# A change to a kernel

A Trainium2 kernel in raw Bass. Each change is traced through the code before it is run; then its result is given, and at the end why.

## The inputs

From the reference program:

~~~python
kernel_name = 'mk_cond_resid_d4_seqx_r8_13f0e5'
~~~

The reference program's inputs, by name, type and shape:

~~~text
x: float32 [64, 32, 512]
itok_B_2_6: int32 [64]
itok_B_0_15: int32 [64]
itok_B_0_7: int32 [64]
L0_cond_W_gate: float32 [1376, 512]
L0_cond_W_up: float32 [1376, 512]
L0_cond_W_down: float32 [512, 1376]
L0_cond_A_gate: float32 [1, 16, 16, 512]
L0_cond_B_gate: float32 [1, 16, 1376, 16]
L0_cond_A_up: float32 [1, 16, 16, 512]
L0_cond_B_up: float32 [1, 16, 1376, 16]
L0_cond_A_down: float32 [1, 16, 16, 1376]
L0_cond_B_down: float32 [1, 16, 512, 16]
L1_cond_weights: float32 [16, 32, 32]
L2_cond_W: float32 [512, 512]
L2_cond_Wr: float32 [8, 512]
L2_cond_A: float32 [8, 16, 512]
L2_cond_B: float32 [8, 512, 16]
L3_cond_weights: float32 [16, 32, 32]
~~~

## The kernel

This version passes the check below. Parts that the changes do not touch are left out, as marked.

~~~python
from contextlib import ExitStack
import numpy as np
import concourse.bass as bass
from concourse import mybir
F32 = mybir.dt.float32
F32R = mybir.dt.float32r
I32 = mybir.dt.int32
U32 = mybir.dt.uint32
ALU = mybir.AluOpType
ACT = mybir.ActivationFunctionType
AX_X = mybir.AxisListType.X
P = 128
BATCHES, CH, H = 64, 32, 512
F = 1376
RANK = 16
ADAPTERS = 16
CONDS = 16
EXPERTS = 8
LORA_SCALE = 0.5
LANG_BIAS = 5.0
SCALING = 2.0
ROWS = BATCHES * CH
HC = H // P
NT = ROWS // P
TB = P // CH
TR = TB * RANK
FC = -(-F // P)
CHUNKS = [(1024, F), (0, 512), (512, 1024)]
NC = len(CHUNKS)
STEPS = NT * NC
AW = 2 * TR
GATE0 = CHUNKS[0][1] - CHUNKS[0][0]
GATE0_PITCH = AW + GATE0 + AW
HALF = H // 2
AD_HALF = TR // 2
D_COLS = HALF + AD_HALF
A_GU = HC * 2 * RANK
A_WORDS = A_GU + FC * RANK
W13_FIRST = 8
BD = 6
H_HALF = EXPERTS * RANK // 2
L2_WIDTH = (HALF + H_HALF, HALF + H_HALF + EXPERTS)
L2_COLS = sum(L2_WIDTH)
def cw(f):
    return min(P, F - f * P)
def width(n):
    return CHUNKS[n][1] - CHUNKS[n][0]
def pieces_of(n):
    return range(CHUNKS[n][0] // P, -(-CHUNKS[n][1] // P))
CONST_COLS = {}
def const_array():
    p = np.arange(P)
    blocks = {
        "ident": np.eye(P),
        "scale_ch": LORA_SCALE * (p[:, None] // CH == np.arange(TB)[None, :]),
        "is_rank": p[:, None] // RANK % TB == np.arange(TB)[None, :],
        "is_ch": p[:, None] // CH == np.arange(TB)[None, :],
        "row_rank": (p % RANK)[:, None],
        "row_ch": (p % CH)[:, None],
        "row": p[:, None],
        "iota": np.broadcast_to(np.arange(EXPERTS), (P, EXPERTS)),
# ... lines 62 to 67 left out
CONSTS = const_array()
ORDER = [(0, 0), (0, 1), (1, 0), (0, 2), (1, 1), (1, 2)] + [(i, n) for i in range(2, NT) for n in range(NC)]
FREE = 6
def step_of(i, n):
    return ORDER.index((i, n))
def slot(s):
    return (0, 1, 2, 0, 1, 0)[s] if s < FREE else (s + 1) % 2
def slot_before(s):
    return max((k for k in range(s) if slot(k) == slot(s)), default=None)
def down_no(s):
    i, n = ORDER[s]
    return i * NC + n
def gu_done(i):
    return step_of(i, NC - 1) + 1
def x_pieces(i):
    return [(0, HC // 2), (HC // 2, HC)] if i == 0 else [(0, HC)]
def wgu_items(n, m):
    return [("wgu", n, m, c) for c in range(HC)]
def wd_items(n):
    return [("wd", f) for f in pieces_of(n)]
def first_items():
    w = wgu_items(0, 0)
    return [("x", 0, 0), w[0], w[1], ("x", 0, 1), w[2], w[3]] + wgu_items(0, 1) + [("x", 1, 0)]
def plain_loads(s):
    if s < 0:
        return (first_items() + wgu_items(1, 0) + wgu_items(1, 1) + wgu_items(2, 0) + wd_items(0) + wgu_items(2, 1)
                + wd_items(1) + wd_items(2))
    if s == 4:
        return [("x", 2, 0)]
    i, n = ORDER[s]
    return [("x", i + 1, 0)] if n == 0 and 2 <= i < NT - 1 else []
def a_items(i):
    return [("a", i, b) for b in range(TB)]
def gathers(s):
    if s < FREE:
        return {-1: a_items(0) + [("b", 0), ("b", 1)] + a_items(1),
                0: [("b", 2)],
                1: [("b", 3)],
                2: [("bd", 0), ("b", 4)],
                3: [("b", 5)] + a_items(2),
                4: [("b", 6)],
                5: [("bd", 1)]}[s]
    i, n = ORDER[s]
    out = []
    if s + 1 < STEPS:
        out.append(("b", s + 1))
    if n < 2 and i + 1 < NT:
        out += [("a", i + 1, b) for b in range(n * TB // 2, (n + 1) * TB // 2)]
    if n == 2:
        out.append(("bd", i))
    if 0 <= s - W13_FIRST < NT:
        out.append(("w13", s - W13_FIRST))
    return out
def lane_jobs(s):
    if s <= FREE:
        w2u = wgu_items(2, 1)
        return {-1: first_items() + [("at", 0)],
                0: wgu_items(1, 0) + [("tm", 0), ("b", 0), ("t", 0)] + wgu_items(1, 1) + [("b", 1), ("gate", 0)],
                1: [("at", 1)] + wgu_items(2, 0) + [("gate", 1), ("tm", 1), ("adt", 0), w2u[0], ("t", 1)] + w2u[1:],
                2: [("b", 2), ("adt", 1)] + wd_items(0) + [("act", 0), ("b", 3), ("gate", 2)],
                3: [("gate", 3)] + wd_items(1) + [("act", 1), ("b", 4)],
                4: [("gate", 4), ("bd", 0)] + wd_items(2) + [("act", 2), ("b", 5), ("x", 2, 0)],
                5: [("tdm", 0), ("td", 0), ("act", 3), ("x1", 0), ("at", 2), ("gate", 5), ("b", 6)],
                6: [("act", 4), ("tm", 2), ("act", 5), ("t", 2), ("adt", 2), ("bd", 1), ("tdm", 1), ("gate", 6),
                    ("b", 7)]}[s]
    i, n = divmod(s, NC)
    jobs = []
    if n == 0:
        if i < NT:
            jobs.append(("tm", i))
        jobs.append(("act", s - 1))
        if i < NT:
            jobs += [("t", i), ("bd", i - 1), ("tdm", i - 1), ("gate", s), ("b", s + 1)]
        else:
            jobs += [("bd", i - 1), ("tdm", i - 1), ("td", i - 1), ("x1", i - 1)]
    elif n == 1:
        jobs += [("td", i - 1), ("act", s - 1), ("x1", i - 1)]
        if i + 1 < NT:
            jobs.append(("x", i + 1, 0))
        jobs += [("gate", s), ("b", s + 1)]
    else:
        jobs.append(("act", s - 1))
        if i + 1 < NT:
            jobs.append(("at", i + 1))
        jobs.append(("gate", s))
        if i + 1 < NT:
            jobs += [("b", s + 1), ("adt", i + 1)]
    return jobs
NO_SPLIT = ("gate", "tm", "tdm", "x1")
def bass_conditioned_residual_chain(nc, x_t, x_rows, it_lora, it_cond, it_lang, wgu, wd, a_all, b_d,
                                    w13, w2ra_t, b2, consts, *rest):
    b_gu, (out,) = rest[:NC], rest[NC:]
    splits = [j for s in range(-1, STEPS + 1) for j in lane_jobs(s) if j[0] not in NO_SPLIT]
    split_no = {j: n + 1 for n, j in enumerate(splits)}
    with ExitStack() as ctx:
        def sb(name, shape, dt=F32, stack=ctx):
            return stack.enter_context(nc.sbuf_tensor(name, [P, *shape], dt))
        def ps(name, shape, stack=ctx):
            return stack.enter_context(nc.psum_tensor(name, [P, *shape], F32))
        def sb_raw(name, shape, stack=ctx):
            with nc.sbuf_tensor(name + "_raw", [P, *shape], F32) as raw:
                pass
            return sb(name, shape, F32R, stack), raw
        def sem(name):
            return ctx.enter_context(nc.semaphore(name))
        const_sb = sb("const_sb", [CONSTS.shape[1]])
        itok = sb("itok", [3, BATCHES], I32)
        sel = sb("sel", [3, NT])
        warm = sb("warm", [1])
        idx_batch = sb("idx_batch", [BATCHES], U32)
        idx_rank = sb("idx_rank", [NT], U32)
        idx_ch = sb("idx_ch", [NT], U32)
        w13_raw = sb("w13_raw", [NT, 2 * CH])
        x_scratch = nc.dram_tensor("x_after_l0", [ROWS, H], F32, kind="Internal").ap()
        def const(name):
            a, b = CONST_COLS[name]
            return const_sb[:, a:b]
        ident = const("ident")
        mem_a = ExitStack()
        a_raw = sb("a_raw", [TB, A_WORDS], F32, mem_a)
        xt0, xt0_raw = sb_raw("xt0", [2, HC, P], mem_a)
        wg0_sb, wg0_raw = sb_raw("wg0_sb", [2, HC, GATE0_PITCH], mem_a)
        wu0_sb, wu0_raw = sb_raw("wu0_sb", [2, HC, GATE0], mem_a)
        w1_sb, w1_raw = sb_raw("w1_sb", [2, 2, HC, width(1)], mem_a)
        w2_sb, w2_raw = sb_raw("w2_sb", [2, 2, HC, width(2)], mem_a)
        xt1, xt1_raw = sb_raw("xt1", [2, HC, P], mem_a)
        xt, xt_raw = (xt0, xt1), (xt0_raw, xt1_raw)
        wd_sb, wd_raw = sb_raw("wd_sb", [FC, 2, 2, AD_HALF + HALF + AD_HALF], mem_a)
        act = sb("act", [2, H], F32, mem_a)
        with nc.sbuf_tensor("a_raw1", [P, TB, A_WORDS], F32) as a_raw1:
            pass
        act_hl = sb("act_hl", [2, 2, HC, P], F32R, mem_a)
        b_sel, b_raw = sb_raw("b_sel", [2, 2, 2 * H], mem_a)
        t_m = sb("t_m", [2, 2, TR], F32, mem_a)
        t_hl = sb("t_hl", [2, 2, P], F32R, mem_a)
        picked = t_m[:, 0, 0, :]
        td = sb("td", [2, TR], F32, mem_a)
        td_hl = sb("td_hl", [P], F32R, mem_a)
        bd_hl, bd_hl_raw = sb_raw("bd_hl", [2, H], mem_a)
        x_res = sb("x_res", [2, H], F32, mem_a)
        mem_a.close()
        banks_a = ExitStack()
        gu_ps = {i: [ps(f"gu_ps{i}_{m}", [H], banks_a) for m in range(2)] for i in (1, 0)}
        down_ps = ps("down_ps", [2, H], banks_a)
        act_t = ps("act_t", [HC, P], banks_a)
        t_ps = ps("t_ps", [HC, P], banks_a)
        banks_a.close()
        x1 = sb("x1", [2, H])
        route = sb("route", [2, 64])
        w2ra_hl, w2ra_raw = sb_raw("w2ra_hl", [2, HC, L2_COLS])
        x2 = sb("x2", [3, H])
        bd_raw = sb("bd_raw", [2, 2, P])
        lang5 = sb("lang5", [NT, EXPERTS])
        order = sb("order", [2, EXPERTS], U32)
        x1_hl = sb("x1_hl", [2, 2, H], F32R)
        bd13_hl = sb("bd13_hl", [BD, 2, 2, P], F32R)
        b2_hl, b2_raw = sb_raw("b2_hl", [2, H])
        hg = sb("hg", [2, P])
        hgt_hl = sb("hgt_hl", [2, 2, P], F32R)
        x2t_hl = sb("x2t_hl", [2, 2, HC, P], F32R)
        x3 = sb("x3", [3, H])
        x3_hl = sb("x3_hl", [2, 2, H], F32R)
        y = sb("y", [2, H])
        l1_ps = ps("l1_ps", [H])
        x2t_ps = ps("x2t_ps", [HC, P])
        l2_ps = [ps(f"l2_ps{i}", [2, H]) for i in range(2)]
        hgt_ps = ps("hgt_ps", [H])
        l3_ps = ps("l3_ps", [H])
        def pieces(t):
            return [(0, H)] if t < NT - 1 else [(0, HALF), (HALF, H)]
        def l3_of(t, n):
            a, b = pieces(t)[n]
            return (l3_ps if t < NT - 1 else (l1_ps, hgt_ps)[n])[:, a:b]
        def halves(v, a, b):
            return v[:, a:b].rearrange("p (j n) -> p j n", n=HALF)
        def base_of(t, a, b):
            return l2_ps[t % 2][:, a // HALF:b // HALF, 0:HALF]
        def logits_of(t):
            at = L2_WIDTH[0]
            return l2_ps[t % 2][:, 1, at:at + EXPERTS]
        def h_of(t):
            return l2_ps[t % 2][:, :, HALF:HALF + H_HALF].rearrange("p j (e r) -> p j e r", r=RANK)
# ... lines 250 to 264 left out
        s_tm = sem("s_tm")
        s_tt = sem("s_tt")
        s_gu = sem("s_gu")
        s_silu = sem("s_silu")
        s_mul = sem("s_mul")
        s_actt = sem("s_actt")
        s_hi = sem("s_hi")
        s_lo = sem("s_lo")
        s_d = sem("s_d")
        s_tdm = sem("s_tdm")
        s_tdt = sem("s_tdt")
        s_dl = sem("s_dl")
        s_x1 = sem("s_x1")
        s_w = [sem(f"s_w{c}") for c in range(HC + 1)]
        s_w13 = sem("s_w13")
        s_x1in = [sem(f"s_x1in{i}") for i in range(2)]
        s_whi = sem("s_whi")
        s_wlo = sem("s_wlo")
        s_lang = sem("s_lang")
        s_bd = sem("s_bd")
        s_bdhi = sem("s_bdhi")
        s_bdlo = sem("s_bdlo")
        s_x1hi = sem("s_x1hi")
        s_x1lo = sem("s_x1lo")
        s_l1 = sem("s_l1")
        s_x2 = sem("s_x2")
        s_x2t = sem("s_x2t")
        s_x2thi = sem("s_x2thi")
        s_x2tlo = sem("s_x2tlo")
# ... lines 294 to 305 left out
        s_x3lo = sem("s_x3lo")
        s_l3 = sem("s_l3")
        s_y = sem("s_y")
        s_out = [sem(f"s_out{i}") for i in range(2)]
# ... lines 310 to 317 left out
        def gate_moving(i, n, c):
            if n or i < 2:
                return wgu_parts(n, 0, c)[1:]
            at = i % 2 * AW
            return [wg0_sb[:, part, c, at:at + AW + GATE0] for part in range(2)]
        def a_slot(i):
            return slice(0, AW) if i % 2 == 0 else slice(AW + GATE0, GATE0_PITCH)
        def bank(s, m):
            return gu_ps[slot(s)][m][:] if slot(s) < 2 else down_ps[:, m, :]
        def gate_of(s):
            i, n = ORDER[s]
            at = AW if n == 0 and i % 2 == 0 else 0
            return bank(s, 0)[:, at:at + width(n)]
        def up_of(s):
            return bank(s, 1)[:, 0:width(ORDER[s][1])]
        def t_of(i):
            at = 0 if i % 2 == 0 else GATE0
            return bank(step_of(i, 0), 0)[:, at:at + AW]
        def act_of(s):
            w = width(ORDER[s][1])
            return act[:, slot(s), 0:w] if slot(s) < 2 else x_res[:, 1, 0:w]
        def base_cols(i):
            at = (1 - i % 2) * AD_HALF
            return down_ps[:, :, at:at + HALF]
        def td_of(i):
            at = i % 2 * HALF
            return down_ps[:, :, at:at + AD_HALF]
# ... lines 345 to 375 left out
        def a_of(job):
            kind, i = job
            raw = a_raw1 if i == 1 else a_raw
            if kind == "at":
                return [(raw[:, :, 0:A_GU].rearrange("p b (c w) -> p c b w", c=HC),
                         *[wg0_sb[:, part, :, a_slot(i)].rearrange("p c (b w) -> p c b w", b=TB)
                           for part in range(2)])]
            out = []
            for half in range(2):
                first = half * TB // 2
                cols = slice(0, AD_HALF) if i % 2 == 0 else slice(AD_HALF + HALF, 2 * AD_HALF + HALF)
                out.append((raw[:, first:first + TB // 2, A_GU:].rearrange("p b (c r) -> p c b r", r=RANK),
                            *[wd_sb[:, :, part, half, cols].rearrange("p c (b r) -> p c b r", r=RANK)
                              for part in range(2)]))
            return out
        def w2_parts(n):
            if n < HC:
                return w2ra_raw[:, 1, n, :], w2ra_hl[:, 0, n, :], w2ra_hl[:, 1, n, :]
            return b2_raw[:, 1, :], b2_hl[:, 0, :], b2_hl[:, 1, :]
        def s_lo_of(job):
            return split_no[job]
        def chunk_done(n):
            return STEPS - NC + n + 1
        block = ctx.enter_context(nc.Block())
        @block.sync
        def _(sp):
            def store_tile(i):
                sp.wait_ge(s_x1, i + 1)
                sp.dma_start(x_scratch[i * P:(i + 1) * P, :], x_res[:, i % 2, :]).then_inc(s_xout[i % 2], 16)
            def load(it):
                kind = it[0]
# ... lines 407 to 411 left out
                elif kind == "wd":
                    src = wd[it[1] * P:it[1] * P + cw(it[1]), :].rearrange("p (j n) -> p j n", n=HALF)
                else:
                    _, i, h = it
                    if i >= 2:
                        sp.wait_ge(s_gu, gu_done(i - 2))
                    a, b = x_pieces(i)[h]
                    src = x_t[:, i, a * P:b * P].rearrange("p (c n) -> p c n", n=P)
                sp.dma_start(dst, src).then_inc(landing(it)[0], 16)
            def load_tile(t):
                sp.wait_ge(s_xout[t % 2], 16 * (t // 2 + 1))
                if t >= 2:
                    sp.wait_ge(s_x2, t - 1)
                sp.dma_start(x1[:, t % 2, :], x_scratch[t * P:(t + 1) * P, :]).then_inc(s_x1in[t % 2], 16)
            sp.dma_start(const_sb[:], consts).then_inc(s_const, 16)
            for s in range(-1, STEPS):
                for it in plain_loads(s):
                    load(it)
                if s == 0:
                    sp.dma_start(itok[:, 1, :], it_cond.partition_broadcast(P)).then_inc(s_const2, 16)
                    sp.dma_start(itok[:, 2, :], it_lang.partition_broadcast(P)).then_inc(s_const2, 16)
                if s == STEPS - 3:
                    sp.wait_ge(s_lo, s_lo_of(("adt", NT - 1)))
                    load_tile(0)
                    load_tile(1)
                if s == STEPS - 2:
                    sp.wait_ge(s_gu, chunk_done(0))
                    for c in range(HC):
                        sp.dma_start(w2_parts(c)[0], w2ra_t[c * P:(c + 1) * P, :]).then_inc(s_w[c], 16)
                if s == STEPS - 1:
                    sp.wait_ge(s_gu, chunk_done(1))
                    sp.dma_start(w2_parts(HC)[0], b2).then_inc(s_w[HC], 16)
                if s == 4:
                    sp.dma_start(x_res[:, 0, :], x_rows[0:P, :]).then_inc(s_xin[0], 16)
                if s == 5:
                    store_tile(0)
                    sp.wait_ge(s_actt, down_no(2) + 1)
                    sp.dma_start(x_res[:, 1, :], x_rows[P:2 * P, :]).then_inc(s_xin[1], 16)
                if s >= FREE:
                    i, n = ORDER[s]
                    if n == 1:
                        store_tile(i - 1)
                    if n == 2:
                        sp.wait_ge(s_xout[i % 2], 16 * (i // 2))
                        sp.dma_start(x_res[:, i % 2, :], x_rows[i * P:(i + 1) * P, :]).then_inc(s_xin[i % 2], 16)
            load_tile(2)
            load_tile(3)
            store_tile(NT - 1)
            for t in range(4, NT + 5):
                if t < NT:
                    load_tile(t)
                if t >= 5:
                    u = t - 5
                    for n, (a, b) in enumerate(pieces(u)):
                        sp.wait_ge(s_y, u + n + 1)
                        sp.dma_start(out[u * P:(u + 1) * P, a:b], y[:, u % 2, a:b]).then_inc(s_out[u % 2], 16)
            for i in range(2):
                sp.wait_ge(s_out[i], 16 * sum(len(pieces(t)) for t in range(i, NT, 2)))
        @block.gpsimd
        def _(pool):
            def gather(dst, table, idx, s):
                nc.gpsimd.indirect_dma_start(
                    out=dst, out_offset=None, in_=table,
                    in_offset=bass.IndirectOffsetOnAxis(ap=idx, axis=0)).then_inc(s, 16)
            def gather_item(it):
                kind = it[0]
                if kind == "a":
                    _, i, b = it
                    if b == 0 and i == 0:
                        pool.wait_ge(s_idx, IDX_BATCH)
                    elif b == 0 and i >= 2:
                        pool.wait_ge(s_lo, s_lo_of(("adt", 0 if i == 2 else i - 1)))
                    at = i * TB + b
                    dst, landed = (a_raw1, s_a1_in) if i == 1 else (a_raw, s_a_in)
                    gather(dst[:, b, :], a_all, idx_batch[:, at:at + 1], landed)
                elif kind == "b":
                    s = it[1]
                    if s == 0:
                        pool.wait_ge(s_idx, IDX_RANK)
                    if s >= 2:
                        pool.wait_ge(s_gu, s - 1)
                    i, n = ORDER[s]
                    gather(parts(it)[0], b_gu[n], idx_rank[:, i:i + 1], landing(it)[0])
                elif kind == "bd":
                    i = it[1]
                    if i >= 1:
                        pool.wait_ge(s_dl, i)
                    gather(parts(it)[0], b_d, idx_rank[:, i:i + 1], landing(it)[0])
                else:
                    t = it[1]
                    if t == 0:
                        pool.wait_ge(s_idx, N_IDX)
                    gather(w13_raw[:, t, :], w13, idx_ch[:, t:t + 1], s_w13)
            def block_diagonals(t):
                if t >= 2:
                    pool.wait_ge(s_bdlo, t - 1)
                if t == 0:
                    pool.wait_ge(s_gu, chunk_done(0))
                    pool.wait_ge(s_w13, 16 * NT)
                for m in range(2):
                    ins = pool.tensor_tensor(
                        bd_raw[:, t % 2, m, :].rearrange("p (b d) -> p b d", b=TB),
                        w13_raw[:, t, m * CH:(m + 1) * CH].unsqueeze(1).to_broadcast([P, TB, CH]),
                        const("is_ch").unsqueeze(2).to_broadcast([P, TB, CH]), ALU.mult)
                ins.then_inc(s_bd, 1)
            def lows(t):
                pool.wait_ge(s_bdhi, t + 1)
                pool.tensor_tensor(bd13_hl[:, t % BD, 1, :, :], bd_raw[:, t % 2, :, :],
                                   bd13_hl[:, t % BD, 0, :, :].bitcast(F32), ALU.subtract).then_inc(s_bdlo, 1)
                pool.wait_ge(s_x1hi, t + 1)
                pool.tensor_tensor(x1_hl[:, t % 2, 1, :], x1[:, t % 2, :],
                                   x1_hl[:, t % 2, 0, :].bitcast(F32), ALU.subtract).then_inc(s_x1lo, 1)
            def low_x3(t):
                pool.wait_ge(s_x3hi, t + 1)
                pool.tensor_tensor(x3_hl[:, t % 2, 1, :], x3[:, t % 3, :],
                                   x3_hl[:, t % 2, 0, :].bitcast(F32), ALU.subtract).then_inc(s_x3lo, 1)
            for s in range(-1, STEPS):
                for job in gathers(s):
                    gather_item(job)
                if s == STEPS - 2:
                    block_diagonals(0)
                    block_diagonals(1)
                if s == STEPS - 1:
                    lows(0)
                    lows(1)
            block_diagonals(2)
            lows(2)
            for t in range(3, NT + 4):
                if t < NT:
                    block_diagonals(t)
                if 4 <= t < NT + 3:
                    low_x3(t - 4)
                if t < NT:
                    lows(t)
        @block.scalar
        def _(sc):
            sc.dma_start(itok[:, 0, :], it_lora.partition_broadcast(P)).then_inc(s_const, 16)
            sc.wait_ge(s_warm, 1)
            sc.activation(warm[:], warm[:], ACT.Silu)
            def hi(out_, in_):
                sc.copy(out_, in_).then_inc(s_hi, 1)
            def hi_all(operands):
                for raw, h, _ in operands:
                    ins = sc.copy(h, raw)
                ins.then_inc(s_hi, 1)
            def job_hi(job):
                kind = job[0]
                if kind in ("x1", "tm", "tdm"):
                    return
                if kind == "gate":
                    s = job[1]
                    sc.wait_ge(s_gu, s + 1)
                    if slot_before(s) is not None:
                        sc.wait_ge(s_actt, down_no(slot_before(s)) + 1)
                    sc.activation(act_of(s), gate_of(s), ACT.Silu).then_inc(s_silu, 1)
                elif kind == "act":
                    d = job[1]
                    sc.wait_ge(s_actt, d + 1)
                    if d == 0:
                        sc.wait_ge(s_lo, s_lo_of(("adt", 1)))
                    if d >= 2:
                        sc.wait_ge(s_d, d - 1)
                    for k, j0, j1 in act_blocks(d):
                        ins = sc.copy(act_hl[0:k, d % 2, 0, j0:j1, :], act_t[0:k, j0:j1, :])
                    ins.then_inc(s_hi, 1)
                elif kind == "at":
                    if job[1] == 1:
                        sc.wait_ge(s_a1_in, 16 * TB)
                    else:
                        sc.wait_ge(s_a_in, 16 * TB * max(job[1], 1))
                    hi_all(a_of(job))
                elif kind == "adt":
                    i = job[1]
                    if i >= 2:
                        sc.wait_ge(s_d, (i - 1) * NC)
                    hi_all(a_of(job))
                elif kind == "t":
                    i = job[1]
                    sc.wait_ge(s_tt, i + 1)
                    if i >= 2:
                        sc.wait_ge(s_gu, gu_done(i - 2))
                    hi(t_hl[:, i % 2, :, :], t_ps[:, 0:2, :])
                elif kind == "td":
                    i = job[1]
                    sc.wait_ge(s_tdt, i + 1)
                    if i >= 1:
                        sc.wait_ge(s_dl, i)
                    hi(td_hl[:], t_ps[:, 2, :])
                else:
                    landed, value = landing(job)
                    sc.wait_ge(landed, value)
                    raw, h, _ = parts(job)
                    hi(h, raw)
            def high_x2t(t):
                sc.wait_ge(s_x2t, t + 1)
                if t >= 2:
                    sc.wait_ge(s_base, t - 1)
                sc.copy(x2t_hl[:, t % 2, 0, :, :], x2t_ps[:]).then_inc(s_x2thi, 1)
            def high_hgt(t):
                sc.wait_ge(s_hgt, t + 1)
                if t >= 2:
                    sc.wait_ge(s_l2, t - 1)
                sc.copy(hgt_hl[:, t % 2, 0, :], hgt_ps[:, 0:P]).then_inc(s_hgthi, 1)
            def high_x3(t):
                if t >= 2:
                    sc.wait_ge(s_l3, t - 1)
                for n, (a, b) in enumerate(pieces(t)):
                    sc.wait_ge(s_x3, t + n + 1)
                    sc.copy(x3_hl[:, t % 2, 0, a:b], x3[:, t % 3, a:b]).then_inc(s_x3hi, 1)
            def exponential(t):
                sc.wait_ge(s_gap, t + 1)
                sc.activation(route[:, t % 2, 17:18], route[:, t % 2, 16:17], ACT.Exp, scale=-1.0).then_inc(s_exp, 1)
            def highs(t):
                if t == 0:
                    sc.wait_ge(s_gu, chunk_done(1))
                sc.wait_ge(s_bd, t + 1)
                if t >= BD:
                    sc.wait_ge(s_l3, t - BD + 1)
                sc.copy(bd13_hl[:, t % BD, 0, :, :], bd_raw[:, t % 2, :, :]).then_inc(s_bdhi, 1)
                sc.wait_ge(s_x1in[t % 2], 16 * (t // 2 + 1))
                if t >= 2:
                    sc.wait_ge(s_l1, t - 1)
                sc.copy(x1_hl[:, t % 2, 0, :], x1[:, t % 2, :]).then_inc(s_x1hi, 1)
            def high_w2(n):
                sc.wait_ge(s_w[n], 16)
                raw, h, _ = w2_parts(n)
                sc.copy(h, raw).then_inc(s_whi, 1)
            for s in range(-1, STEPS + 1):
                for job in lane_jobs(s):
                    if job == ("gate", STEPS - 1):
                        highs(1)
                    if job == ("td", NT - 1):
                        highs(2)
                        high_w2(HC)
                        high_x2t(1)
                    job_hi(job)
                if s == STEPS - 2:
                    for n in range(HC):
                        high_w2(n)
                    highs(0)
                if s == STEPS - 1:
                    high_x2t(0)
            for i in range(NT + 1):
                if i >= 1:
                    high_hgt(i - 1)
                    if i + 1 < NT:
                        high_x2t(i + 1)
                if i < NT:
                    exponential(i)
                if 1 <= i < NT - 1:
                    high_x3(i - 1)
                if i + 3 < NT:
                    highs(i + 3)
            high_x3(NT - 2)
            high_x3(NT - 1)
        @block.vector
        def _(ve):
            sub = [0]
            def step(ins):
                sub[0] += 1
                ins.then_inc(s_idx, 1)
                ve.wait_ge(s_idx, sub[0])
            def pick(n, mask, k):
                t = BATCHES // k
                step(ve.tensor_tensor(picked.rearrange("p (t k) -> p t k", k=k),
                                      itok[:, n, :].rearrange("p (t k) -> p t k", k=k),
                                      const(mask).unsqueeze(1).to_broadcast([P, t, k]), ALU.mult))
                step(ve.tensor_reduce(sel[:, n, 0:t], picked.rearrange("p (t k) -> p t k", k=k), AX_X, ALU.add))
            def batch_indices():
                ve.wait_ge(s_const, 32)
                step(ve.tensor_scalar(idx_batch[:], itok[:, 0, :], float(P), const("row"), ALU.mult, ALU.add))
                assert sub[0] == IDX_BATCH
            def rank_indices():
                pick(0, "is_rank", TB)
                step(ve.tensor_scalar(idx_rank[:], sel[:, 0, :], float(RANK), const("row_rank"),
                                      ALU.mult, ALU.add))
                assert sub[0] == IDX_RANK
            def tile_indices():
                ve.wait_ge(s_const2, 32)
                pick(1, "is_ch", TB)
                step(ve.tensor_scalar(idx_ch[:], sel[:, 1, :], float(CH), const("row_ch"), ALU.mult, ALU.add))
                pick(2, "is_ch", TB)
                assert sub[0] == N_IDX
            def lo(out_, raw, high):
                return ve.tensor_tensor(out_, raw, high.bitcast(F32), ALU.subtract)
            def mask_t(i):
                ve.wait_ge(s_tx, i + 1)
# ... lines 699 to 701 left out
                for m in range(2):
                    ins = ve.tensor_tensor(
                        t_m[:, m, :, :].rearrange("p d (b r) -> p d b r", r=RANK),
                        t[:, m, :, :].unsqueeze(1).to_broadcast([P, 2, TB, RANK]),
                        const("scale_ch").unsqueeze(1).unsqueeze(3).to_broadcast([P, 2, TB, RANK]), ALU.mult)
                ins.then_inc(s_tm, 1)
            def mask_td(i):
# ... lines 709 to 711 left out
                for d in range(2):
                    ins = ve.tensor_tensor(
                        td[:, d, :].rearrange("p (j b r) -> p j b r", j=2, r=RANK),
                        td_of(i).rearrange("p j (b r) -> p j b r", r=RANK),
                        const("scale_ch").rearrange("p (j b) -> p j b", j=2).unsqueeze(3).to_broadcast(
                            [P, 2, TB // 2, RANK]), ALU.mult)
                ins.then_inc(s_tdm, 1)
            def job_lo(job):
# ... lines 720 to 756 left out
            def add_x2(t):
                ve.wait_ge(s_l1, t + 1)
                if t >= 3:
                    ve.wait_ge(s_x3, t - 2)
                ve.tensor_tensor(x2[:, t % 3, :], x1[:, t % 2, :], l1_ps[:], ALU.add).then_inc(s_x2, 1)
            def low_x2t(t):
                ve.wait_ge(s_x2thi, t + 1)
                ve.tensor_tensor(x2t_hl[:, t % 2, 1, :, :], x2t_ps[:], x2t_hl[:, t % 2, 0, :, :].bitcast(F32),
                                 ALU.subtract).then_inc(s_x2tlo, 1)
            chain = [0]
            def link(ins):
                chain[0] += 1
                ins.then_inc(s_dve, 1)
                ve.wait_ge(s_dve, chain[0])
            def routing_parts(t):
                r = route[:, t % 2, :]
                return (r[:, 0:8], r[:, 8:16], r[:, 16:17], r[:, 17:18], r[:, 18:19], r[:, 19:20], r[:, 20:21],
                        r[:, 24:32], r[:, 32:40], r[:, 40:48])
            def route_top(t):
                logits, top, gap, _, _, _, _, ids, _, _ = routing_parts(t)
                ve.wait_ge(s_logits, t + 1)
                if t == 0:
                    ve.wait_ge(s_lang, 2)
                link(ve.tensor_tensor(logits, logits_of(t), lang5[:, t, :], ALU.add))
                link(ve.max(top, logits))
                ve.tensor_tensor(gap, top[:, 0:1], top[:, 1:2], ALU.subtract).then_inc(s_gap, 1)
                link(ve.max_index(order[:, t % 2, :], top, logits))
                link(ve.tensor_copy(ids, order[:, t % 2, :]))
            def route_gates(t):
                _, _, _, e, e1, w0, w1, ids, g0, g1 = routing_parts(t)
                ve.wait_ge(s_exp, t + 1)
                link(ve.tensor_scalar(e1, e, 1.0, 1.0 / SCALING, ALU.add, ALU.mult))
                link(ve.reciprocal(w0, e1))
                link(ve.tensor_tensor(w1, w0, e, ALU.mult))
                ve.tensor_scalar(g0, const("iota"), ids[:, 0:1], w0, ALU.is_equal, ALU.mult)
                link(ve.tensor_scalar(g1, const("iota"), ids[:, 1:2], w1, ALU.is_equal, ALU.mult))
                link(ve.tensor_tensor(g0, g0, g1, ALU.add))
                if t >= 2:
                    ve.wait_ge(s_hgt, t - 1)
                ve.wait_ge(s_base, t + 1)
                ve.tensor_tensor(hg[:, t % 2, :].rearrange("p (j e r) -> p j e r", j=2, r=RANK), h_of(t),
                                 g0.rearrange("p (j e) -> p j e", j=2).unsqueeze(3).to_broadcast(
                                     [P, 2, EXPERTS // 2, RANK]), ALU.mult).then_inc(s_hg, 1)
            def low_hgt(t):
                ve.wait_ge(s_hgthi, t + 1)
                ve.tensor_tensor(hgt_hl[:, t % 2, 1, :], hgt_ps[:, 0:P], hgt_hl[:, t % 2, 0, :].bitcast(F32),
                                 ALU.subtract).then_inc(s_hgtlo, 1)
            def add_x3(t):
                if t >= 3:
                    ve.wait_ge(s_y, t - 2)
                for n, (a, b) in enumerate(pieces(t)):
                    ve.wait_ge(s_l2, t + n + 1)
                    ve.tensor_tensor(halves(x3[:, t % 3, :], a, b), halves(x2[:, t % 3, :], a, b), base_of(t, a, b),
                                     ALU.add).then_inc(s_x3, 1)
            def low_last_x3():
                t = NT - 1
                for n, (a, b) in enumerate(pieces(t)):
                    ve.wait_ge(s_x3hi, t + n + 1)
                    ve.wait_ge(s_x3lo, t + n)
                    ve.tensor_tensor(x3_hl[:, t % 2, 1, a:b], x3[:, t % 3, a:b],
                                     x3_hl[:, t % 2, 0, a:b].bitcast(F32), ALU.subtract).then_inc(s_x3lo, 1)
            def add_y(t):
                if t >= 2:
                    ve.wait_ge(s_out[t % 2], 16 * (t // 2))
                for n, (a, b) in enumerate(pieces(t)):
                    ve.wait_ge(s_l3, t + n + 1)
                    ve.tensor_tensor(y[:, t % 2, a:b], x3[:, t % 3, a:b], l3_of(t, n),
                                     ALU.add).then_inc(s_y, 1)
            ve.memset(warm[:], 0.0).then_inc(s_warm, 1)
            batch_indices()
            def low_w2(n):
                ve.wait_ge(s_whi, n + 1)
                raw, h, l = w2_parts(n)
                lo(l, raw, h).then_inc(s_wlo, 1)
            for s in range(-1, STEPS + 1):
                for job in lane_jobs(s):
                    if job == ("wgu", 0, 0, 2):
                        rank_indices()
                    if job == ("gate", STEPS - 1):
                        ve.tensor_tensor(lang5[:], const("iota").unsqueeze(1).to_broadcast([P, NT, EXPERTS]),
                                         sel[:, 2, :].unsqueeze(2).to_broadcast([P, NT, EXPERTS]),
                                         ALU.is_equal).then_inc(s_lang, 1)
                        ve.wait_ge(s_lang, 1)
# ... lines 840 to 843 left out
                        add_x2(1)
                        low_w2(HC)
                    if job == ("td", NT - 1):
                        low_x2t(1)
                    if job == ("x1", NT - 1):
                        add_x2(2)
                    job_lo(job)
                if s == 4:
                    tile_indices()
                if s == STEPS - 2:
                    for n in range(HC):
                        low_w2(n)
                if s == STEPS - 1:
                    low_x2t(0)
            route_gates(0)
            for i in range(NT + 2):
                if 1 <= i <= NT:
                    low_hgt(i - 1)
                if i == NT:
                    add_y(NT - 3)
                if 1 <= i < NT:
                    route_top(i)
                if i == NT - 1:
                    route_gates(i)
                if 1 <= i and i + 1 < NT:
                    low_x2t(i + 1)
                if 1 <= i <= NT:
                    add_x3(i - 1)
                if i == NT:
                    low_last_x3()
                if 1 <= i < NT - 1:
                    route_gates(i)
                if 1 <= i and i + 2 < NT:
                    add_x2(i + 2)
                if i >= 2 and i != NT - 1:
                    add_y(i - 2)
        @block.tensor
        def _(pe):
            def product(out_, stationary, moving, start, stop):
                pe.matmul(out_, stationary[0], moving[0], start=start, stop=False, skip_group_check=True)
                pe.matmul(out_, stationary[0], moving[1], start=False, stop=False, skip_group_check=True)
                return pe.matmul(out_, stationary[1], moving[0], start=False, stop=stop, skip_group_check=True)
            def stacked(out_, stationary, moving):
                pe.matmul(out_, stationary, moving[0], start=False, stop=False, skip_group_check=True)
                return pe.matmul(out_, stationary, moving[1], start=False, stop=True, skip_group_check=True)
            def x_of(i, c):
                return xt[i % 2][:, 0, c, :], xt[i % 2][:, 1, c, :]
            def x_a(i):
                pe.wait_ge(s_lo, s_lo_of(("at", i)))
                for c in range(HC):
                    mm = product(t_of(i), x_of(i, c), [wg0_sb[:, part, c, a_slot(i)] for part in range(2)], False, False)
                mm.then_inc(s_tx, 1)
# ... lines 896 to 923 left out
            def adapters(s):
# ... lines 925 to 929 left out
                for m in range(2):
                    mm = stacked((gate_of, up_of)[m](s), t_hl[:, i % 2, m, :],
                                 [b_sel[:, s % 2, part, m * w:(m + 1) * w] for part in range(2)])
                mm.then_inc(s_gu, 1)
            def transpose_act(d):
                i, n = divmod(d, NC)
# ... lines 936 to 963 left out
            def transpose_td(i):
                pe.wait_ge(s_tdm, i + 1)
                pe.transpose(t_ps[:, 2, :], td[:].rearrange("p d n -> p (d n)"), ident).then_inc(s_tdt, 1)
            def down_adapters(i):
                pe.wait_ge(s_lo, max(s_lo_of(("td", i)), s_lo_of(("bd", i))))
                for half in range(2):
                    cols = slice(half * HALF, (half + 1) * HALF)
                    mm = stacked(base_cols(i)[:, half, :], td_hl[:], [bd_hl[:, part, cols] for part in range(2)])
                mm.then_inc(s_dl, 1)
            def mix(bank, t, m, x_hl):
                return product(bank, (bd13_hl[:, t % BD, 0, m, :], bd13_hl[:, t % BD, 1, m, :]),
                               (x_hl[:, t % 2, 0, :], x_hl[:, t % 2, 1, :]), True, True)
            def l1(t):
                pe.wait_ge(s_x1lo, t + 1)
                if t == 0:
                    pe.wait_ge(s_mul, STEPS - 1)
                else:
                    pe.wait_ge(s_x2, t)
                mix(l1_ps[:], t, 0, x1_hl).then_inc(s_l1, 1)
            def transpose_x2(t):
                pe.wait_ge(s_x2, t + 1)
                if t >= 1:
                    pe.wait_ge(s_x2tlo, t)
                for c in range(HC):
                    mm = pe.transpose(x2t_ps[:, c, :], x2[:, t % 3, c * P:(c + 1) * P], ident)
                mm.then_inc(s_x2t, 1)
            def l2_base(t, half, c0=0, c1=HC):
                if half == 1:
                    pe.wait_ge(s_x2tlo, t + 1)
                    if t == 0:
                        pe.wait_ge(s_mul, STEPS)
                    if t == 1:
                        pe.wait_ge(s_x1, NT)
# ... lines 997 to 1023 left out
            def l3(t):
# ... lines 1025 to 1029 left out
                for n, (a, b) in enumerate(pieces(t)):
                    pe.wait_ge(s_x3lo, t + n + 1)
                    mix(l3_of(t, n), t, 1, x3_hl[:, :, :, a:b]).then_inc(s_l3, 1)
            def whole(part, s):
                part(s, 0, HC)
# ... lines 1035 to 1077 left out
            adapters(6)
            for s in range(FREE + 1, STEPS):
                i, n = ORDER[s]
                gate(s, 0, HC // 2)
# ... lines 1082 to 1086 left out
                if n == 1:
                    down_adapters(i - 1)
                if s == STEPS - 1:
                    l1(0)
                up(s, HC // 2, HC)
                if n == 0:
                    transpose_t(i)
                else:
                    adapters(s)
                if s == STEPS - 1:
                    transpose_x2(0)
                down(s - 1)
                if n == 0:
                    adapters(s)
            transpose_act(STEPS - 1)
            l2_base(0, 1)
            l1(1)
            down(STEPS - 1)
            transpose_x2(1)
            l2_base(0, 0, 0, HC // 2)
# ... lines 1107 to 1127 left out
IDX_BATCH = 1
IDX_RANK = IDX_BATCH + 3
N_IDX = IDX_RANK + 3 + 2
CHUNKS_AT = [sum(width(k) for k in range(n)) for n in range(NC)]
def act_blocks(s):
    ks = [cw(f) for f in pieces_of(s % NC)]
    full = sum(k == P for k in ks)
    return [(P, 0, full)] + [(k, full, full + 1) for k in ks[full:]]
def kernel(**inputs):
# ... lines 1137 to 1139 left out
    def chunk_t(w, n):
        return w.T[:, CHUNKS[n][0]:CHUNKS[n][1]].reshape(HC, P, -1).transpose(1, 0, 2).reshape(P, -1)
# ... lines 1142 to 1151 left out
    arrays = {
# ... lines 1153 to 1158 left out
        "b_d": a["L0_cond_B_down"][0].transpose(0, 2, 1).reshape(ab, H),
        "w13": np.concatenate([a["L1_cond_weights"], a["L3_cond_weights"]], axis=2).reshape(CONDS * CH, 2 * CH),
        "w2ra_t": np.concatenate([a["L2_cond_W"][:HALF], a_l2[:H_HALF], a["L2_cond_W"][HALF:], a_l2[H_HALF:],
                                  a["L2_cond_Wr"]]).T,
# ... lines 1163 to 1169 left out
    args = [nc.dram_tensor(k, v.shape, mybir.dt.from_np(v.dtype), kind="ExternalInput").ap()
            for k, v in arrays.items()]
    args.append(nc.dram_tensor("out", (ROWS, H), F32, kind="ExternalOutput").ap())
    bass_conditioned_residual_chain(nc, *args)
    r = run_bass_kernel_spmd(nc, [arrays], core_ids=[0])
    return r.results[0]["out"].reshape(BATCHES, CH, H)
~~~

## The check

Each version is built for the chip and then run in the instruction-level simulator with its race detector on. The run must end, and the outputs must be finite and agree with the reference within bounds. A version can fail by a data race, a semaphore race, a deadlock, NaN or inf, wrong values, a read of memory that it has not written, or a refusal by the build. The simulator fills memory that was never written with NaN and refuses most reads of bytes that still belong to an earlier tile.

## Change 1, to the kernel above

~~~diff
--- before.py
+++ after.py
@@ -37,7 +37,7 @@
 A_GU = HC * 2 * RANK
 A_WORDS = A_GU + FC * RANK
 W13_FIRST = 8
-BD = 6
+BD = 8
 H_HALF = EXPERTS * RANK // 2
 L2_WIDTH = (HALF + H_HALF, HALF + H_HALF + EXPERTS)
 L2_COLS = sum(L2_WIDTH)
@@ -177,8 +177,8 @@
         idx_batch = sb("idx_batch", [BATCHES], U32)
         idx_rank = sb("idx_rank", [NT], U32)
         idx_ch = sb("idx_ch", [NT], U32)
-        w13_raw = sb("w13_raw", [NT, 2 * CH])
         x_scratch = nc.dram_tensor("x_after_l0", [ROWS, H], F32, kind="Internal").ap()
+        bd_scratch = nc.dram_tensor("bd13", [NT, P, 4 * P], F32, kind="Internal").ap()
         def const(name):
             a, b = CONST_COLS[name]
             return const_sb[:, a:b]
@@ -205,6 +205,9 @@
         td_hl = sb("td_hl", [P], F32R, mem_a)
         bd_hl, bd_hl_raw = sb_raw("bd_hl", [2, H], mem_a)
         x_res = sb("x_res", [2, H], F32, mem_a)
+        w13_raw = sb("w13_raw", [2, 2 * CH], F32, mem_a)
+        bd_raw = sb("bd_raw", [2, P], F32, mem_a)
+        bd_hl13 = sb("bd_hl13", [2, 2, P], F32R, mem_a)
         mem_a.close()
         banks_a = ExitStack()
         gu_ps = {i: [ps(f"gu_ps{i}_{m}", [H], banks_a) for m in range(2)] for i in (1, 0)}
@@ -216,11 +219,10 @@
         route = sb("route", [2, 64])
         w2ra_hl, w2ra_raw = sb_raw("w2ra_hl", [2, HC, L2_COLS])
         x2 = sb("x2", [3, H])
-        bd_raw = sb("bd_raw", [2, 2, P])
         lang5 = sb("lang5", [NT, EXPERTS])
         order = sb("order", [2, EXPERTS], U32)
+        bd13_hl = sb("bd13_hl", [BD, 2, 2, P], F32R)
         x1_hl = sb("x1_hl", [2, 2, H], F32R)
-        bd13_hl = sb("bd13_hl", [BD, 2, 2, P], F32R)
         b2_hl, b2_raw = sb_raw("b2_hl", [2, H])
         hg = sb("hg", [2, P])
         hgt_hl = sb("hgt_hl", [2, 2, P], F32R)
@@ -276,7 +278,9 @@
         s_dl = sem("s_dl")
         s_x1 = sem("s_x1")
         s_w = [sem(f"s_w{c}") for c in range(HC + 1)]
-        s_w13 = sem("s_w13")
+        s_w13 = [sem(f"s_w13_{i}") for i in range(2)]
+        s_bdout = sem("s_bdout")
+        s_bdin = [sem(f"s_bdin{i}") for i in range(BD)]
         s_x1in = [sem(f"s_x1in{i}") for i in range(2)]
         s_whi = sem("s_whi")
         s_wlo = sem("s_wlo")
@@ -423,6 +427,15 @@
                 if t >= 2:
                     sp.wait_ge(s_x2, t - 1)
                 sp.dma_start(x1[:, t % 2, :], x_scratch[t * P:(t + 1) * P, :]).then_inc(s_x1in[t % 2], 16)
+            def store_bd(t):
+                sp.wait_ge(s_bdlo, t + 1)
+                sp.dma_start(bd_scratch[t, :, :], bd_hl13[:].bitcast(F32).rearrange("p a m n -> p (a m n)")).then_inc(s_bdout, 16)
+            def load_bd(t):
+                sp.wait_ge(s_bdout, 16 * (t + 1))
+                if t >= BD:
+                    sp.wait_ge(s_l3, t - BD + 1)
+                sp.dma_start(bd13_hl[:, t % BD, :, :, :].bitcast(F32).rearrange("p a m n -> p (a m n)"),
+                             bd_scratch[t, :, :]).then_inc(s_bdin[t % BD], 16)
             sp.dma_start(const_sb[:], consts).then_inc(s_const, 16)
             for s in range(-1, STEPS):
                 for it in plain_loads(s):
@@ -430,6 +443,8 @@
                 if s == 0:
                     sp.dma_start(itok[:, 1, :], it_cond.partition_broadcast(P)).then_inc(s_const2, 16)
                     sp.dma_start(itok[:, 2, :], it_lang.partition_broadcast(P)).then_inc(s_const2, 16)
+                if 0 <= s - W13_FIRST - 2 < NT:
+                    store_bd(s - W13_FIRST - 2)
                 if s == STEPS - 3:
                     sp.wait_ge(s_lo, s_lo_of(("adt", NT - 1)))
                     load_tile(0)
@@ -438,9 +453,13 @@
                     sp.wait_ge(s_gu, chunk_done(0))
                     for c in range(HC):
                         sp.dma_start(w2_parts(c)[0], w2ra_t[c * P:(c + 1) * P, :]).then_inc(s_w[c], 16)
+                    for t in range(3):
+                        load_bd(t)
                 if s == STEPS - 1:
                     sp.wait_ge(s_gu, chunk_done(1))
                     sp.dma_start(w2_parts(HC)[0], b2).then_inc(s_w[HC], 16)
+                    for t in range(3, BD):
+                        load_bd(t)
                 if s == 4:
                     sp.dma_start(x_res[:, 0, :], x_rows[0:P, :]).then_inc(s_xin[0], 16)
                 if s == 5:
@@ -460,6 +479,8 @@
             for t in range(4, NT + 5):
                 if t < NT:
                     load_tile(t)
+                if BD <= t < NT:
+                    load_bd(t)
                 if t >= 5:
                     u = t - 5
                     for n, (a, b) in enumerate(pieces(u)):
@@ -501,23 +522,24 @@
                     t = it[1]
                     if t == 0:
                         pool.wait_ge(s_idx, N_IDX)
-                    gather(w13_raw[:, t, :], w13, idx_ch[:, t:t + 1], s_w13)
+                    if t >= 2:
+                        pool.wait_ge(s_bd, t - 1)
+                    gather(w13_raw[:, t % 2, :], w13, idx_ch[:, t:t + 1], s_w13[t % 2])
             def block_diagonals(t):
-                if t >= 2:
-                    pool.wait_ge(s_bdlo, t - 1)
-                if t == 0:
-                    pool.wait_ge(s_gu, chunk_done(0))
-                    pool.wait_ge(s_w13, 16 * NT)
+                pool.wait_ge(s_w13[t % 2], 16 * (t // 2 + 1))
+                if t >= 1:
+                    pool.wait_ge(s_bdlo, t)
                 for m in range(2):
                     ins = pool.tensor_tensor(
-                        bd_raw[:, t % 2, m, :].rearrange("p (b d) -> p b d", b=TB),
-                        w13_raw[:, t, m * CH:(m + 1) * CH].unsqueeze(1).to_broadcast([P, TB, CH]),
+                        bd_raw[:, m, :].rearrange("p (b d) -> p b d", b=TB),
+                        w13_raw[:, t % 2, m * CH:(m + 1) * CH].unsqueeze(1).to_broadcast([P, TB, CH]),
                         const("is_ch").unsqueeze(2).to_broadcast([P, TB, CH]), ALU.mult)
                 ins.then_inc(s_bd, 1)
-            def lows(t):
+            def low_bd(t):
                 pool.wait_ge(s_bdhi, t + 1)
-                pool.tensor_tensor(bd13_hl[:, t % BD, 1, :, :], bd_raw[:, t % 2, :, :],
-                                   bd13_hl[:, t % BD, 0, :, :].bitcast(F32), ALU.subtract).then_inc(s_bdlo, 1)
+                pool.tensor_tensor(bd_hl13[:, 1, :, :], bd_raw[:], bd_hl13[:, 0, :, :].bitcast(F32),
+                                   ALU.subtract).then_inc(s_bdlo, 1)
+            def low_x1(t):
                 pool.wait_ge(s_x1hi, t + 1)
                 pool.tensor_tensor(x1_hl[:, t % 2, 1, :], x1[:, t % 2, :],
                                    x1_hl[:, t % 2, 0, :].bitcast(F32), ALU.subtract).then_inc(s_x1lo, 1)
@@ -528,21 +550,20 @@
             for s in range(-1, STEPS):
                 for job in gathers(s):
                     gather_item(job)
-                if s == STEPS - 2:
-                    block_diagonals(0)
-                    block_diagonals(1)
+                t = s - W13_FIRST - 2
+                if 0 <= t < NT:
+                    low_bd(t)
+                if 0 <= t + 1 < NT:
+                    block_diagonals(t + 1)
                 if s == STEPS - 1:
-                    lows(0)
-                    lows(1)
-            block_diagonals(2)
-            lows(2)
+                    low_x1(0)
+                    low_x1(1)
+            low_x1(2)
             for t in range(3, NT + 4):
-                if t < NT:
-                    block_diagonals(t)
                 if 4 <= t < NT + 3:
                     low_x3(t - 4)
                 if t < NT:
-                    lows(t)
+                    low_x1(t)
         @block.scalar
         def _(sc):
             sc.dma_start(itok[:, 0, :], it_lora.partition_broadcast(P)).then_inc(s_const, 16)
@@ -621,13 +642,14 @@
             def exponential(t):
                 sc.wait_ge(s_gap, t + 1)
                 sc.activation(route[:, t % 2, 17:18], route[:, t % 2, 16:17], ACT.Exp, scale=-1.0).then_inc(s_exp, 1)
-            def highs(t):
+            def high_bd(t):
+                sc.wait_ge(s_bd, t + 1)
+                if t >= 1:
+                    sc.wait_ge(s_bdout, 16 * t)
+                sc.copy(bd_hl13[:, 0, :, :], bd_raw[:]).then_inc(s_bdhi, 1)
+            def high_x1(t):
                 if t == 0:
                     sc.wait_ge(s_gu, chunk_done(1))
-                sc.wait_ge(s_bd, t + 1)
-                if t >= BD:
-                    sc.wait_ge(s_l3, t - BD + 1)
-                sc.copy(bd13_hl[:, t % BD, 0, :, :], bd_raw[:, t % 2, :, :]).then_inc(s_bdhi, 1)
                 sc.wait_ge(s_x1in[t % 2], 16 * (t // 2 + 1))
                 if t >= 2:
                     sc.wait_ge(s_l1, t - 1)
@@ -639,16 +661,18 @@
             for s in range(-1, STEPS + 1):
                 for job in lane_jobs(s):
                     if job == ("gate", STEPS - 1):
-                        highs(1)
+                        high_x1(1)
                     if job == ("td", NT - 1):
-                        highs(2)
+                        high_x1(2)
                         high_w2(HC)
                         high_x2t(1)
                     job_hi(job)
+                if 0 <= s - W13_FIRST - 1 < NT:
+                    high_bd(s - W13_FIRST - 1)
                 if s == STEPS - 2:
+                    high_x1(0)
                     for n in range(HC):
                         high_w2(n)
-                    highs(0)
                 if s == STEPS - 1:
                     high_x2t(0)
             for i in range(NT + 1):
@@ -661,7 +685,7 @@
                 if 1 <= i < NT - 1:
                     high_x3(i - 1)
                 if i + 3 < NT:
-                    highs(i + 3)
+                    high_x1(i + 3)
             high_x3(NT - 2)
             high_x3(NT - 1)
         @block.vector
@@ -782,12 +806,14 @@
                 ve.tensor_tensor(gap, top[:, 0:1], top[:, 1:2], ALU.subtract).then_inc(s_gap, 1)
                 link(ve.max_index(order[:, t % 2, :], top, logits))
                 link(ve.tensor_copy(ids, order[:, t % 2, :]))
-            def route_gates(t):
-                _, _, _, e, e1, w0, w1, ids, g0, g1 = routing_parts(t)
+            def route_weights(t):
+                _, _, _, e, e1, w0, w1, _, _, _ = routing_parts(t)
                 ve.wait_ge(s_exp, t + 1)
                 link(ve.tensor_scalar(e1, e, 1.0, 1.0 / SCALING, ALU.add, ALU.mult))
                 link(ve.reciprocal(w0, e1))
                 link(ve.tensor_tensor(w1, w0, e, ALU.mult))
+            def route_gates(t):
+                _, _, _, _, _, w0, w1, ids, g0, g1 = routing_parts(t)
                 ve.tensor_scalar(g0, const("iota"), ids[:, 0:1], w0, ALU.is_equal, ALU.mult)
                 link(ve.tensor_scalar(g1, const("iota"), ids[:, 1:2], w1, ALU.is_equal, ALU.mult))
                 link(ve.tensor_tensor(g0, g0, g1, ALU.add))
@@ -855,6 +881,7 @@
                         low_w2(n)
                 if s == STEPS - 1:
                     low_x2t(0)
+            route_weights(0)
             route_gates(0)
             for i in range(NT + 2):
                 if 1 <= i <= NT:
@@ -864,9 +891,12 @@
                 if 1 <= i < NT:
                     route_top(i)
                 if i == NT - 1:
+                    route_weights(i)
                     route_gates(i)
                 if 1 <= i and i + 1 < NT:
                     low_x2t(i + 1)
+                if 1 <= i < NT - 1:
+                    route_weights(i)
                 if 1 <= i <= NT:
                     add_x3(i - 1)
                 if i == NT:
@@ -975,6 +1005,7 @@
                                (x_hl[:, t % 2, 0, :], x_hl[:, t % 2, 1, :]), True, True)
             def l1(t):
                 pe.wait_ge(s_x1lo, t + 1)
+                pe.wait_ge(s_bdin[t % BD], 16 * (t // BD + 1))
                 if t == 0:
                     pe.wait_ge(s_mul, STEPS - 1)
                 else:
~~~

### Trace

1. Hunks in order.
- `BD` goes from 6 to 8, the slots of `bd13_hl`.
- The permanent `w13_raw` [16,64] goes, and DRAM `bd_scratch` [16,128,512] comes.
- In `mem_a`, after `x_res`: `w13_raw` [2,64], `bd_raw` [2,128], `bd_hl13` [2,2,128].
- In the second phase `bd_raw` goes and `bd13_hl` moves ahead of `x1_hl`.
- Semaphores: two `s_w13`, one `s_bdout`, eight `s_bdin`.
- Sync: `store_bd` and `load_bd`.
- Pool: gathers into two slots; `block_diagonals` and `low_bd` inside the step loop; `low_x1` separate.
- Scalar: `high_bd` in the loop; `high_x1(0)` ahead of `high_w2`.
- Vector: `route_weights` split from `route_gates`.
- Tensor: `l1` waits on `s_bdin`.

2. Space. The base loses 16*64*4 = 4096 B. `mem_a` gains 512 + 1024 + 2048 = 3584 B, so its peak falls by 512 B. All sizes are multiples of 32, so the first phase fits where the old one did. The second phase ends near offset 90432, far below.

3. First-phase offsets from the base, in bytes: `a_raw` 0, `xt0` 4864, `wg0_sb` 8960, `wu0_sb` 28416, `w1_sb` 39680, `w2_sb` 72448, `xt1` 105216, `wd_sb` 109312, `x_res` 202496 to 206592, then the three new buffers to 210176. Nothing of the second phase reaches the new buffers, and they alias nothing else.

4. Second phase: `x1` 0, `route` 4096, `w2ra_hl` 4608, `x2` 25344, `lang5` 31488, `order` 32000, `bd13_hl` 32064 to 48448, `x1_hl` to 56640, `b2_hl` to 60736, `hg` to 61760, `hgt_hl` to 63808, `x2t_hl` to 72000, `x3` to 78144, `x3_hl` to 86336, `y` to 90432. Do the moved buffers still have the right guard?
- `bd13_hl` slots 0 to 2 span 32064 to 38208, all in `wu0_sb`. `load_bd(0..2)` follow `sp.wait_ge(s_gu, chunk_done(0))`, value 46, which step 45 (15,0) gives.
- Slot 3 spans 38208 to 40256, across `wu0_sb` and `w1_sb`; slots 4 to 7 lie in `w1_sb`. They follow `chunk_done(1)` = 47.
- `x1_hl` lies in `w1_sb`; `high_x1(0)` waits for 47.
- `b2_hl` stays in `w1_sb`, behind 47. `lang5` was in `wu0_sb` at 33536 and still is.
- `x3` begins 448 B inside `w1_sb` and runs into `w2_sb`; it straddled both before. Its first write follows layer-2 products that come after the last tile.
The overlay waits match the new addresses.

5. Bank of the ring through the first trips. Pool s=8 gathers w13 0; s=9 gathers 1, then `block_diagonals(0)` waits `s_w13[0] >= 16`. Scalar lane 9 ends with `high_bd(0)`, waiting `s_bd >= 1`. Pool s=10 gathers 2 after `s_bd >= 1`, so slot 0 has been read; `low_bd(0)` waits `s_bdhi >= 1`; `block_diagonals(1)` waits `s_bdlo >= 1`. Sync s=10 runs `store_bd(0)` on `s_bdlo >= 1`. Lane 10 runs `high_bd(1)`: `s_bd >= 2`, `s_bdout >= 16`.
Middle, t=7: gather at s=15 after `s_bd >= 6`, blocks at 16 on `s_w13[1] >= 64`, high at 16, low and store at 17.
Last, t=15: gather 23, blocks and high 24, low and store 25. The count is 16 of each.

6. Can `bd_hl13` be overwritten while the store reads it? `high_bd(t)` waits `s_bdout >= 16 * t`; `low_bd(t)` follows it through `s_bdhi`. `bd_raw` is rewritten only after `s_bdlo >= t`, and `low_bd(t-1)` had itself waited for the scalar read. All eight Q7 cores are covered, because the waits are on completion semaphores as the Trainium skill asks between dependent Pool instructions.

7. Semaphore sharing. The Trainium skill warns that two DMAs in flight on one semaphore can satisfy each other's count. On `s_w13[k]`, gather t+2 is issued after pool waited for gather t. On `s_bdout`, store t+1 needs `s_bdlo >= t+2`, hence `high_bd(t+1)`, hence 16*(t+1). On `s_bdin[k]`, load t+8 waits for `s_l3 >= t+1`, and l3(t) follows `l1(t)`, which waited for load t. One is in flight each time.

8. Cycle through the step loop? At lane s the scalar blocks at its end on pool s and sync s. Pool s waits `s_gu >= s` for `b`(s+1), while the scalar's own `gate` of that lane already needed s+1. From step 9 on, the `a` gathers at n<2 wait for `adt` of an earlier lane; the `bd` gather at n=2 waits for `down_adapters(i-1)` at (i,1). Then `low_bd(s-10)` needs lane s-1 only. Sync s needs `store_tile` of s-1, whose x1 comes from lane s-1, and x loads need `s_gu >= s`. Each edge points back, so no cycle is in the printed lines.

9. Scratch read: `load_bd(t)` waits `16 * (t + 1)` on serialized stores, so row t has landed. In the tail, iteration t=8 loads slot 0 after `s_l3 >= 1`; sync had already waited for y(2) in iteration 7. At t=15 it needs 8. `load_tile(t)` stands at the same place, so `l1(t)` is held no later than by that. `l1(8)` waits `s_bdin[0] >= 32`; `l1(15)` waits `s_bdin[7] >= 32`.

10. Removed waits. `highs` held `s_l3` for slot reuse; `load_bd` now holds it. `block_diagonals(0)` held `chunk_done(0)` for the overlaid `bd_raw`, which is no longer overlaid. `s_x1lo` used to imply the block lows; `l1` now waits on `s_bdin` itself, and l3 follows it on the tensor engine.

11. `high_x1(0)` moved before `high_w2`: at the end of lane 46, `gate` 46 has already needed `s_gu >= 47`, and `load_tile(0)` is issued at sync s=45. The w2 loads do not depend on it.

12. Routing: `route_weights(i)` now waits `s_exp >= i+1` before `add_x3(i-1)`. Scalar `exponential(i)` precedes `high_x3(i-1)`; before it stand `high_x3(i-2)`, fed by vector trip i-1, and `high_x1(i+2)`, fed by y(i-4) and l1(i). The gap comes from `route_top(i)` just before. Tiles 0, 1 to 14 and 15 each get weights then gates; w0 and w1 are linked writes.

13. Operands. `bd_raw[:]` is [128,2,128] and matches `bd_hl13[:, 0, :, :]`. Both DMAs see F32 [128,512] on each side through `bitcast(F32)`, so there is no cast on the sync queue, which the Trainium skill reserves to GpSimd. One new thing is a DMA as the writer of an F32R matmul operand; the bytes were rounded by the scalar copy and pool subtraction. Whether the builder demands an F32R producer is not settled by any line, and the Trainium skill does not say.

14. `gate`, `job_lo`, `l2_base` and `parts` are partly left out; none is changed except by address.

15. No fault is met. The riskiest access is `load_bd(3)` into 38208 to 40256 over two weight buffers, closed by `sp.wait_ge(s_gu, chunk_done(1))`. The residual doubt is the F32R producer of step 13. The forecast is that the version should pass.

Verdict before the run: it passes the check (chance of passing: 75 in 100).

### Result

The version passed the check. It also gave the right result on a Trainium2 chip.

## Why change 1 passed

A near version read memory that it had not written, or went out of bounds:

~~~text
RuntimeError: Attempt to read data for sbuf tensor bd_hl13_raw (id: 42) accessed memory that's potentially conflicting with
  - bd_hl13 (line 164, 
~~~

From that version to this one:

~~~diff
--- before.py
+++ after.py
@@ -208,5 +208,5 @@
         w13_raw = sb("w13_raw", [2, 2 * CH], F32, mem_a)
         bd_raw = sb("bd_raw", [2, P], F32, mem_a)
-        bd_hl13, bd_hl13_raw = sb_raw("bd_hl13", [2, 2, P], mem_a)
+        bd_hl13 = sb("bd_hl13", [2, 2, P], F32R, mem_a)
         mem_a.close()
         banks_a = ExitStack()
@@ -222,5 +222,5 @@
         lang5 = sb("lang5", [NT, EXPERTS])
         order = sb("order", [2, EXPERTS], U32)
-        bd13_hl, bd13_raw = sb_raw("bd13_hl", [BD, 2, 2, P])
+        bd13_hl = sb("bd13_hl", [BD, 2, 2, P], F32R)
         x1_hl = sb("x1_hl", [2, 2, H], F32R)
         b2_hl, b2_raw = sb_raw("b2_hl", [2, H])
@@ -430,10 +430,10 @@
             def store_bd(t):
                 sp.wait_ge(s_bdlo, t + 1)
-                sp.dma_start(bd_scratch[t, :, :], bd_hl13_raw[:].rearrange("p a m n -> p (a m n)")).then_inc(s_bdout, 16)
+                sp.dma_start(bd_scratch[t, :, :], bd_hl13[:].bitcast(F32).rearrange("p a m n -> p (a m n)")).then_inc(s_bdout, 16)
             def load_bd(t):
                 sp.wait_ge(s_bdout, 16 * (t + 1))
                 if t >= BD:
                     sp.wait_ge(s_l3, t - BD + 1)
-                sp.dma_start(bd13_raw[:, t % BD, :, :, :].rearrange("p a m n -> p (a m n)"),
+                sp.dma_start(bd13_hl[:, t % BD, :, :, :].bitcast(F32).rearrange("p a m n -> p (a m n)"),
                              bd_scratch[t, :, :]).then_inc(s_bdin[t % BD], 16)
             sp.dma_start(const_sb[:], consts).then_inc(s_const, 16)
~~~

The place where it could most easily have broken is the trip of the split block-diagonals through DRAM. `sb_raw` opens a `_raw` buffer, closes it, then allocates an F32R buffer under the plain name, meant for the same bytes. The scalar copy writes `bd_hl13[:, 0, :, :]` and the Pool subtraction writes `bd_hl13[:, 1, :, :]`, both under the F32R name; nothing writes `bd_hl13_raw`.

The near version's store read `bd_hl13_raw[:]`. Its message names that read and calls the memory "potentially conflicting with" `bd_hl13`. The deciding rule comes from the message and the check's statement: most reads are refused where the bytes belong to another tile, even at the same address with waits in place. The passing line reads `bd_hl13[:].bitcast(F32)`, so writer and reader share one name, while both DMA sides stay F32. The Trainium skill says an F32R destination always casts and that casts belong to GpSimd's queue, so the view is needed on the sync queue for the load.

The load changed likewise, from `bd13_raw` to `bd13_hl[...].bitcast(F32)`, with the matmuls reading `bd13_hl`. The old load with the new store was not run; it is likely refused too.

Ordering holds by `sc.wait_ge(s_bdout, 16 * t)` before each rewrite and by `sp.wait_ge(s_bdout, 16 * (t + 1))` before each load.

The trace in hindsight. The forecast was right. Steps 3 to 7 and 9 decided it: addresses, the one-deep `bd_hl13` handshake and the DRAM counts recount correctly (210176, 90432, 46, 47, 64 and 32 among them). No step that bears on the forecast is false; step 14 calls `gate` and `parts` partly left out, though the definition of neither is printed at all. Step 13 noted that both DMAs use `bitcast(F32)`, but only to exclude a cast; it never asked under which name the stored bytes were written, the fault of the near version. Its open doubt, a DMA as writer of an F32R matmul operand, is settled for this load, from the Internal `bd_scratch` into `bd13_hl`: build, simulator and chip accepted it. Step 8 spoke of printed lines only, with the bodies of `gate` and `job_lo` left out; the run shows no deadlock.

To carry over. When a change sends an on-chip F32R buffer through DRAM, check that each DMA names the same buffer as the engines that write or read those bytes, using a bitcast view rather than a closed alias that nothing wrote.
